# A change to a kernel

A Trainium2 kernel in raw Bass. Each change is traced through the code before it is run; then its result is given, and at the end why.

## The inputs

From the reference program:

~~~python
kernel_name = 'mk_metaformer_d4_conv_nchw384_r4_38385e'
~~~

The reference program's inputs, by name, type and shape:

~~~text
x: float32 [16, 96, 16, 16]
L0_conv_w_large: float32 [96, 1, 13, 13]
L0_conv_w_small: float32 [96, 1, 3, 3]
L0_conv_g_l: float32 [96]
L0_conv_b_l: float32 [96]
L0_conv_m_l: float32 [96]
L0_conv_v_l: float32 [96]
L0_conv_g_s: float32 [96]
L0_conv_b_s: float32 [96]
L0_conv_m_s: float32 [96]
L0_conv_v_s: float32 [96]
L0_conv_g_i: float32 [96]
L0_conv_b_i: float32 [96]
L0_conv_m_i: float32 [96]
L0_conv_v_i: float32 [96]
L0_ffn_gate_w: float32 [96, 4]
L0_ffn_gate_b: float32 [4]
L0_ffn_w1: float32 [4, 96, 384]
L0_ffn_b1: float32 [4, 384]
L0_ffn_w2: float32 [4, 384, 96]
L0_ffn_b2: float32 [4, 96]
L1_conv_Wq: float32 [96, 24]
L1_conv_q_scale: float32 [96]
L1_conv_q_bias: float32 [96]
L1_conv_Wk: float32 [96, 96]
L1_conv_k_scale: float32 [96]
L1_conv_k_bias: float32 [96]
L1_conv_Wv: float32 [192, 96]
L1_conv_v_scale: float32 [192]
L1_conv_v_bias: float32 [192]
L1_conv_Wp: float32 [24, 192]
L1_conv_p_scale: float32 [24]
L1_conv_p_bias: float32 [24]
L1_conv_Wo: float32 [96, 24]
L1_conv_o_scale: float32 [96]
L1_conv_o_bias: float32 [96]
L1_ffn_gate_w: float32 [96, 4]
L1_ffn_gate_b: float32 [4]
L1_ffn_w1: float32 [4, 96, 384]
L1_ffn_b1: float32 [4, 384]
L1_ffn_w2: float32 [4, 384, 96]
L1_ffn_b2: float32 [4, 96]
L2_conv_w_v: float32 [96, 1, 3, 3]
L2_conv_b_v: float32 [96]
L2_conv_w_q: float32 [96, 1, 3, 3]
L2_conv_b_q: float32 [96]
L2_conv_w_k: float32 [96, 1, 3, 3]
L2_conv_b_k: float32 [96]
L2_conv_w_off1: float32 [96, 1, 3, 3]
L2_conv_b_off1: float32 [96]
L2_conv_ln_g: float32 [96]
L2_conv_ln_b: float32 [96]
L2_conv_w_off2: float32 [2, 96]
L2_conv_w_out: float32 [96, 96]
L2_ffn_gate_w: float32 [96, 4]
L2_ffn_gate_b: float32 [4]
L2_ffn_w1: float32 [4, 96, 384]
L2_ffn_b1: float32 [4, 384]
L2_ffn_w2: float32 [4, 384, 96]
L2_ffn_b2: float32 [4, 96]
L3_conv_wq_dw: float32 [96, 1, 3, 3]
L3_conv_wq_bn_g: float32 [96]
L3_conv_wq_bn_b: float32 [96]
L3_conv_wq_bn_m: float32 [96]
L3_conv_wq_bn_v: float32 [96]
L3_conv_wq_pw: float32 [128, 96]
L3_conv_wkv_dw: float32 [96, 1, 3, 3]
L3_conv_wkv_bn_g: float32 [96]
L3_conv_wkv_bn_b: float32 [96]
L3_conv_wkv_bn_m: float32 [96]
L3_conv_wkv_bn_v: float32 [96]
L3_conv_wkv_pw: float32 [256, 96]
L3_conv_wo: float32 [96, 128]
L3_conv_bo: float32 [96]
L3_ffn_W1: float32 [384, 96]
L3_ffn_b1: float32 [384]
L3_ffn_W2: float32 [96, 384]
L3_ffn_b2: float32 [96]
~~~

## The kernel

This version passes the check below. Parts that the changes do not touch are left out, as marked.

~~~python
from contextlib import ExitStack
import numpy as np
import concourse.bass as bass
from concourse import mybir
F32 = mybir.dt.float32
F32R = mybir.dt.float32r
ALU = mybir.AluOpType
ACT = mybir.ActivationFunctionType
AX = mybir.AxisListType
P = 128
C = 96
CB = C + 1
NI = 16
SIDE = 16
PIX = SIDE * SIDE
NT = NI * PIX // P
# ... lines 17 to 19 left out
NG = C // GC
NE, HID = 4, 4 * C
KC = HID // P
GT = 4
GW = GT * P
HEADS, KD, DH = 6, 16, 32
# ... lines 26 to 30 left out
def wait(eng, sem, count):
    if isinstance(count, int) and count <= 0:
        return
    eng.wait_ge(sem, count)
class Chain:
    def __init__(self, eng, sem, start=0):
        self.eng, self.sem, self.start, self.n = eng, sem, start, 0
    def sync(self, ins):
        ins.then_inc(self.sem, 1)
        self.n += 1
        self.eng.wait_ge(self.sem, self.start + self.n)
def layernorm_stats(dve, chain, tiles, stats, mean, var, eps, rows=P):
    n = len(tiles)
    for j, tile in enumerate(tiles):
        last = dve.bn_stats(stats[0:rows, j, :], tile)
    chain.sync(last)
    s = stats[0:rows, 0:n, :]
    dve.tensor_tensor(mean[0:rows, 0:n], s[:, :, 1], s[:, :, 4], ALU.subtract)
    chain.sync(dve.tensor_tensor(var[0:rows, 0:n], s[:, :, 2], s[:, :, 5], ALU.add))
    dve.scalar_tensor_tensor(out=mean[0:rows, 0:n], in0=mean[0:rows, 0:n], scalar=0.25,
                             in1=mean[0:rows, 0:n], op0=ALU.mult, op1=ALU.mult)
    chain.sync(dve.tensor_scalar(var[0:rows, 0:n], var[0:rows, 0:n], 1.0 / C, eps, ALU.mult, ALU.add))
    chain.sync(dve.tensor_tensor(var[0:rows, 0:n], var[0:rows, 0:n], mean[0:rows, 0:n], ALU.add))
def layernorm_apply(dve, chain, tiles, outs, stats, mean, rstd, rows=P):
    n = len(tiles)
    s = stats[0:rows, 0:n, :]
    chain.sync(dve.tensor_tensor(mean[0:rows, 0:n], s[:, :, 1], s[:, :, 4], ALU.add))
    chain.sync(dve.tensor_scalar(mean[0:rows, 0:n], mean[0:rows, 0:n], 0.5, None, ALU.mult))
    for j, (tile, out) in enumerate(zip(tiles, outs)):
        last = dve.tensor_scalar(out, tile, mean[0:rows, j:j + 1], rstd[0:rows, j:j + 1],
                                 ALU.subtract, ALU.mult)
    return last
class Scope:
    def __init__(self, nc, ctx, tag):
        self.nc, self.ctx, self.tag = nc, ctx, tag
    def sb(self, name, shape, dtype=F32):
        return self.ctx.enter_context(self.nc.sbuf_tensor(f"{self.tag}_{name}", shape, dtype))
    def psum(self, name, shape):
        return self.ctx.enter_context(self.nc.psum_tensor(f"{self.tag}_{name}", shape, F32))
    def sem(self, name):
        return self.nc.alloc_semaphore(name=f"{self.tag}_{name}")
# ... lines 72 to 86 left out
class WeightWork:
    def __init__(self, s, T, bank):
        self.T, self.bank = T, bank
        self.w1, self.w2 = T["l3_w1"], T["l3_w2"]
        self.w2f = self.w2[:, :, :].rearrange("p k c -> p (k c)")
        self.ones = s.sb("ones", [P, P])
        self.rs = s.sb("rs", [P, 2, QG])
        self.mu = s.sb("mu", [P, 2, QG])
        self.sg = s.sb("sg", [P, 2, HID])
        self.rs_done, self.mu_in, self.centred, self.signs = (
            s.sem(n) for n in ("rs_done", "mu_in", "centred", "signs"))
# ... lines 98 to 100 left out
        T, rs, mu = self.T, self.rs, self.mu
# ... lines 102 to 120 left out
    def dve_centre(self, dve, chain):
        w1, w2, mu = self.w1, self.w2, self.mu
# ... lines 123 to 138 left out
    def dve_binarise(self, dve, chain):
        w1, w2f, sg = self.w1, self.w2f, self.sg
# ... lines 141 to 145 left out
def l0_conv(nc, T, A):
    with ExitStack() as ctx:
        s = Scope(nc, ctx, "l0c")
        x0 = T["X"]
        xn = s.sb("xn", [P, 2, C, SIDE])
        xt = s.sb("xt", [P, NG, NI, SIDE])
# ... lines 152 to 160 left out
        mhalf = s.sb("mhalf", [P, 3 * NG])
        stats = s.sb("stats", [P, NT, 6])
        mean = s.sb("mean", [P, NT])
        var = s.sb("var", [P, NT])
        rstd = s.sb("rstd", [P, NT])
        conv = s.sb("conv", [P, 2, PIX])
        back = x0[:, :, :].rearrange("p (h x) c -> p h x c", h=2)
        tp = [s.psum(f"tp{i}", [P, 512]) for i in range(2)]
# ... lines 169 to 174 left out
        dve_step, band_done, full_done, xn_done = (s.sem(n) for n in
            ("dve_step", "band_done", "full_done", "xn_done"))
        turned, xt_done, conv_done, conv_out, back_done, back_out = (s.sem(n) for n in
# ... lines 178 to 182 left out
        def _(sp):
# ... lines 184 to 190 left out
        def _(pool):
# ... lines 192 to 201 left out
        def _(act):
# ... lines 203 to 232 left out
        def _(dve):
# ... lines 234 to 281 left out
        def _(pe):
            ident = T["ident"]
# ... lines 284 to 306 left out
            def turn_back(g):
# ... lines 308 to 310 left out
                for h in range(2):
                    last = pe.transpose(bp[g % 2][:, h * P:(h + 1) * P], conv[:, g % 2, h * P:(h + 1) * P],
                                        ident[:, :])
                last.then_inc(back_done, 1)
            conv_group(0)
            for g in range(NG):
                if g + 1 < NG:
                    conv_group(g + 1)
# ... lines 319 to 359 stand in the diff
            with eng.Fori(1, STEPS // 2) as i:
# ... lines 361 to 368 stand in the diff
                for n in range(1, 3):
                    load_expert_weights(sp, T, A, n)
                for h in range(2):
                    half = slice(h * NT // 2, (h + 1) * NT // 2)
                    rows = T["scratch"][h * (NI // 2) * PIX:(h + 1) * (NI // 2) * PIX, :]
                    sp.wait_ge(added, NE * STEPS // 2 * (h + 1))
                    sp.dma_start(rows.rearrange("(p x) c -> p x c", x=SIDE), X[:, half, :]).then_inc(T["stored"][h], 16)
                    sp.wait_ge(T["stored"][h], 16)
# ... lines 377 to 395 stand in the diff
        def _(dve):
# ... lines 397 to 445 stand in the diff
                        x = X[:, GT * g + j, :]
                        last = dve.scalar_tensor_tensor(out=x, in0=b2[:, e, :], scalar=gate[:, p, j, e:e + 1], in1=x,
                                                        op0=ALU.mult, op1=ALU.add)
                    chain.sync(last)
            def expert_sum(g, p, e, chain):
                wait(dve, down_done, NE * g + e + 1)
# ... lines 452 to 456 left out
                dve.sem_inc(added, 1)
            def step(g, p, last):
# ... lines 459 to 466 left out
                if not last:
                    low_of(g + 1, 1 - p)
                    gates_of(g + 1, 1 - p, chain)
                expert_sum(g, p, 2, chain)
# ... lines 471 to 485 stand in the diff
        def _(act):
            def gelus(g, e):
                for k in range(KC):
                    n = e * KC + k
                    if k == 0:
                        wait(act, down_done, NE * (g - 1) + e + 1)
# ... lines 492 to 508 stand in the diff
                gelus(g, 2)
                if not last:
                    turned_out(g + 1, 1 - p)
                gelus(g, 3)
                if not last:
                    gelus(g + 1, 0)
            steps(act, step)
# ... lines 516 to 536 stand in the diff
                    bank = up[n % UPS][:, :]
                    pe.matmul(bank, w1h[:, n, :], xh[:, p, :], start=True, stop=False)
                    pe.matmul(bank, w1l[:, n, :], xh[:, p, :], start=False, stop=False)
                    pe.matmul(bank, w1h[:, n, :], xl[:, p, :], start=False, stop=True).then_inc(up_done, 1)
            def downs(g, e):
                wait(pe, hid_done, NE * KC * g + (e + 1) * KC)
                wait(pe, added, NE * g + e - 1)
                for j in range(GT):
                    for k in range(KC):
                        n = e * KC + k
                        last = pe.matmul(dn[e % 2][:, j * C:(j + 1) * C], hid[:, n, j * P:(j + 1) * P], w2[:, n, :],
                                         start=(k == 0), stop=(k == KC - 1))
# ... lines 549 to 556 stand in the diff
                    downs(g, e - 1)
                    if e == NE - 2 and not last:
                        turn(g + 1)
                if not last:
# ... lines 561 to 569 stand in the diff
    X, ident = T["X"], T["ident"]
    H, NB = HEADS, NI
# ... lines 572 to 575 left out
    with ExitStack() as ctx:
# ... lines 577 to 583 left out
        xn = s.sb("xn", [P, 2, 2, P])
        xi = s.sb("xi", [P, RX, PIX])
        xs = s.sb("xs", [P, RX2, PIX], F32R)
        xl = s.sb("xl", [P, RX2, PIX], F32R)
# ... lines 588 to 597 left out
        stats = s.sb("stats", [P, NT, 6])
        diff = s.sb("diff", [P, NT])
        mean = s.sb("mean", [P, NT])
        var = s.sb("var", [P, NT])
        rstd = s.sb("rstd", [P, NT])
        mhalf = s.sb("mhalf", [P, NT])
# ... lines 604 to 606 left out
        m1, m2, m3 = (s.psum(f"m{i}", [P, 512]) for i in (1, 2, 3))
        unit_bank = (m1, m2, m1)
        names = ("consts", "vs_ones", "w_scaled", "w2_in", "w2_done", "sel_done", "w_high", "w_low", "var_done",
                 "rstd_done", "dve_step", "xn_in", "xn_done", "tok_in", "xi_done", "x_high", "xl_done", "x_low",
# ... lines 611 to 616 stand in the diff
            return 0 <= b < NB
        def operand(kind, b, h):
# ... lines 619 to 622 left out
        def _(pool):
            pool.memset(mhalf[:, :], -0.5).then_inc(S["consts"], 1)
            pool.memset(vs[:, :, :, :], 1.0).then_inc(S["vs_ones"], 1)
            pool.wait_ge(S["consts"], 1)
            def rstd_of(n, part):
                pool.wait_ge(S["var_done"], n + 1)
                pool.tensor_tensor(rstd[:, part], var[:, part], mhalf[:, part], ALU.pow).then_inc(S["rstd_done"], 1)
            rstd_of(0, slice(0, FIRST))
            def twice(b):
                wait(pool, S["xn_in"], b + 1)
                wait(pool, S["x_low"], b - 1)
                pool.tensor_copy(xn[:, b % 2, :, C:CT], xn[:, b % 2, :, C - DS:C]).then_inc(S["xn_done"], 1)
            def tokens_low(b):
                r = b % RX2
                wait(pool, S["x_high"], b + 1)
                pool.tensor_tensor(xl[:, r, :], xi[:, b % RX, :], xs[:, r, :].bitcast(F32), ALU.subtract
                                   ).then_inc(S["xl_done"], 1)
                wait(pool, S["xl_done"], b + 1)
                pool.tensor_copy(xs[C:CT, r, :], xl[C:CT, r, :].bitcast(F32)).then_inc(S["x_low"], 1)
            for st in range(-4, NB):
# ... lines 643 to 646 left out
                if st == -2:
                    pool.wait_ge(S["x_low"], 2)
                    rstd_of(1, slice(FIRST, SECOND))
# ... lines 650 to 655 stand in the diff
            def ln_stats(lo, hi):
                for t in range(lo, hi):
                    last = dve.bn_stats(stats[:, t, :], X[:, t, :])
# ... lines 659 to 668 left out
                dve.sem_inc(S["var_done"], 1)
            def ln_apply(b):
                wait(dve, S["rstd_done"], 1 + (2 * b >= FIRST) + (2 * b >= SECOND))
# ... lines 672 to 741 left out
            for st in range(-2, NB + 2):
# ... lines 743 to 763 left out
                    ln_stats(SECOND, NT)
                if live(st + 1):
# ... lines 766 to 771 stand in the diff
                wait(act, S["tok_in"], b + 1)
                wait(act, S["unit_in"], 3 * (b - RX2 + 1))
                wait(act, S["y_in"], b - RX + 1)
                act.activation(xs[:, b % RX2, :], m3[:, 0:PIX], ACT.Copy)
                act.activation(xi[:, b % RX, :], m3[:, 0:PIX], ACT.Copy).then_inc(S["x_high"], 1)
            def unit_high(b, n):
                wait(act, S["unit_in"], 3 * b + n + 1)
                wait(act, S["unit_done"], 3 * (b - 1) + n + 1)
                act.activation(high[:, n, :], unit_bank[n][:, :], ACT.Copy).then_inc(S["unit_high"], 1)
            def maxima_high(b):
                wait(act, S["nm_in"], b + 1)
                wait(act, S["nm_done"], b)
                act.activation(nmh[:, :], m3[:, 0:PIX], ACT.Copy).then_inc(S["nm_high"], 1)
# ... lines 785 to 805 left out
            act.activation(wh[:, :, :, :].rearrange("p a g n -> p (a g n)"),
                           wqk[:, :, :, :].rearrange("p a g n -> p (a g n)"), ACT.Copy).then_inc(S["w_high"], 1)
            for st in range(-3, NB + 2):
# ... lines 809 to 823 left out
                if live(st - 1):
# ... lines 825 to 830 stand in the diff
                pe.wait_ge(S["w_scaled"], 1)
# ... lines 832 to 835 left out
            def turn_tokens(b):
                wait(pe, S["xn_done"], b + 1)
# ... lines 838 to 842 left out
            def unit(b, n):
                if n == 0:
                    wait(pe, S["w_low"], 1)
                    wait(pe, S["x_low"], b + 1)
                    wait(pe, S["unit_done"], 3 * b)
                elif n == 1:
                    wait(pe, S["added"], b - 3)
                else:
                    wait(pe, S["unit_done"], 3 * b + 1)
# ... lines 852 to 866 left out
            def scores(b, k):
# ... lines 868 to 932 left out
            for st in range(-3, NB + 2):
# ... lines 934 to 943 left out
                if live(st + 1):
                    scores(st + 1, 1)
# ... lines 946 to 951 stand in the diff
                    turn_tokens(st + 3)
# ... lines 953 to 978 left out
def l2_conv(nc, T, A):
    X, ident = T["X"], T["ident"]
    TAPS = KS * KS
    NP = NI // 2
# ... lines 983 to 986 left out
    with ExitStack() as ctx:
# ... lines 988 to 991 left out
        xn = s.sb("xn", [P, 2, 4, C])
# ... lines 993 to 995 left out
        on = s.sb("on", [P, C])
# ... lines 997 to 1005 left out
        at = s.sb("at", [BLK, 2, N3, KPIX])
        oc = s.sb("oc", [C, 2, PIX])
        stats = s.sb("stats", [P, NT, 6])
        diff = s.sb("diff", [P, NT])
        mean = s.sb("mean", [P, NT])
        var = s.sb("var", [P, NT])
        rstd = s.sb("rstd", [P, NT])
        mhalf = s.sb("mhalf", [P, NT])
# ... lines 1014 to 1018 left out
        tp, qp, ky, fp, vp, vb, mix0, mix1 = (s.psum(n, [P, 512]) for n in
# ... lines 1020 to 1024 left out
        names = ("consts", "diag_off", "diag_kq", "tap_done", "var_done", "rstd_done", "dve_step", "xn_done", "turned",
                 "xp_done", "off_in", "off_out", "on_in", "ovar_done", "orstd_done", "on_done", "og_in", "og_out",
# ... lines 1027 to 1032 stand in the diff
        def images(p):
            return xp[:, p % 2, :, :].rearrange("c (i y) x -> c i y x", i=2)
        def make_diag(eng, w):
            return eng.tensor_tensor(diag[:, w, :, :], ident[0:C, 0:C].unsqueeze(1).broadcast_to([C, TAPS, C]),
                                     taps[:, w, :].unsqueeze(2).broadcast_to([C, TAPS, C]), ALU.mult)
        @block.gpsimd
        def _(pool):
            pool.memset(mhalf[:, :], -0.5).then_inc(S["consts"], 1)
            pool.memset(xp[:, :, :, :], 0.0).then_inc(S["consts"], 1)
            pool.wait_ge(S["consts"], 2)
            def rstd_of(n):
                part = slice(*BATCHES[n])
                pool.wait_ge(S["var_done"], n + 1)
                pool.tensor_tensor(rstd[:, part], var[:, part], mhalf[:, part], ALU.pow).then_inc(S["rstd_done"], 1)
            def offsets_rstd(p):
                pool.wait_ge(S["ovar_done"], p + 1)
                pool.tensor_tensor(orstd[:, :], ovar[:, :], mhalf[:, 0:1], ALU.pow).then_inc(S["orstd_done"], 1)
# ... lines 1050 to 1070 left out
            rstd_of(1)
            for p in range(NP):
# ... lines 1073 to 1082 stand in the diff
            def sums(lo, hi):
                for t in range(lo, hi):
                    last = dve.bn_stats(stats[:, t, :], X[:, t, :])
# ... lines 1086 to 1094 left out
            def token_moments(n):
                part = slice(*BATCHES[n])
                moments(stats[:, part, :], diff[:, part], mean[:, part], var[:, part], 1e-6)
                dve.sem_inc(S["var_done"], 1)
            def normalise(p):
                wait(dve, S["rstd_done"], next(n for n, (lo, hi) in enumerate(BATCHES) if 4 * p < hi) + 1)
                wait(dve, S["turned"], p - 1)
# ... lines 1102 to 1150 left out
            for p in range(NP + 2):
# ... lines 1152 to 1169 left out
                if live(p - 1):
                    sampled_out(p - 1, 1)
# ... lines 1172 to 1177 stand in the diff
                wait(act, S["turned"], p + 1)
                wait(act, S["q_in"], p - 1)
                wait(act, S["val_done"], p - 1)
                act.activation(images(p)[:, :, 1:SIDE + 1, 1:SIDE + 1],
                               tp[0:C, :].rearrange("c (i y x) -> c i y x", i=2, x=SIDE), ACT.Copy
                               ).then_inc(S["xp_done"], 1)
            def first_tap(p):
                wait(act, S["xp_done"], p + 1)
                wait(act, S["vt_in"], p - 1)
                act.activation(val[:, p % 2, :, :], xp[:, p % 2, 0:ROWS, 0:SIDE],
                               ACT.Identity, scale=taps[:, 3, 0:1], bias=bias[:, 3:4]).then_inc(S["tap_done"], 1)
# ... lines 1189 to 1221 left out
            def scores_out(p, i):
                wait(act, S["at_in"], 2 * p + i + 1)
                wait(act, S["o_in"], 2 * (p - 1) + i + 1)
                act.activation(at[:, i, :, :].rearrange("p g m -> p (g m)"), mix[i][0:BLK, 0:N3 * KPIX],
                               ACT.Copy, scale=L2_SCALE).then_inc(S["at_out"], 1)
            def outputs_out(p, i):
                wait(act, S["o_in"], 2 * p + i + 1)
                wait(act, S["y_in"], 2 * (p - 1) + i + 1)
                act.activation(oc[:, i, :], mix[i][0:C, N3 * KPIX:N3 * KPIX + PIX], ACT.Copy).then_inc(S["o_out"], 1)
            act.wait_ge(S["consts"], 2)
            tokens_out(0)
            first_tap(0)
            for p in range(NP + 1):
                if live(p):
                    offsets_out(p)
                if live(p - 1):
                    scores_out(p - 1, 0)
# ... lines 1239 to 1244 stand in the diff
                if live(p - 1):
                    outputs_out(p - 1, 0)
                if live(p + 1):
                    tokens_out(p + 1)
                if live(p - 1):
# ... lines 1250 to 1255 stand in the diff
                wait(pe, S["xn_done"], p + 1)
                wait(pe, S["xp_done"], p)
                for t in range(4):
                    ins = pe.transpose(tp[0:C, t * P:(t + 1) * P], xn[:, p % 2, t, :], ident[:, :])
                ins.then_inc(S["turned"], 1)
# ... lines 1261 to 1268 left out
            def conv_offsets(p):
                wait(pe, S["xp_done"], p + 1)
# ... lines 1271 to 1301 left out
            def scores(p, i):
# ... lines 1303 to 1329 left out
            def project(p, i):
                wait(pe, S["o_out"], 2 * p + i + 1)
                wait(pe, S["y_out"], 2 * p + i)
                wait(pe, S["k_out"], min(p + 2, NP))
# ... lines 1334 to 1339 left out
            for p in range(NP + 1):
# ... lines 1341 to 1344 left out
                if live(p - 1):
                    scores(p - 1, 0)
                    scores(p - 1, 1)
                if live(p):
                    turn_offsets(p)
                    if p == 0:
                        pe.wait_ge(S["diag_kq"], 1)
# ... lines 1352 to 1357 stand in the diff
                    sample(p - 1, 0)
                if live(p):
                    turn_back(p)
# ... lines 1361 to 1366 stand in the diff
                if live(p - 1):
                    outputs(p - 1, 0)
                if live(p + 1):
                    turn(p + 1)
# ... lines 1371 to 1383 left out
    d, m, v, st = N["diff"][:, part], N["mean"][:, part], N["var"][:, part], N["stats"][:, part, :]
# ... lines 1385 to 1392 left out
    return eng.tensor_scalar(out, X[:, n, :], N["mean"][:, n:n + 1], N["rstd"][:, n:n + 1], ALU.subtract, ALU.mult)
def l3_conv(nc, T, A):
    X, ident = T["X"], T["ident"]
# ... lines 1396 to 1398 left out
    with ExitStack() as ctx:
# ... lines 1400 to 1408 left out
        xn = s.sb("xn", [P, 2, 2, C])
# ... lines 1410 to 1419 left out
        stats = s.sb("stats", [P, NT, 6])
        diff = s.sb("diff", [P, NT])
        mean = s.sb("mean", [P, NT])
        var = s.sb("var", [P, NT])
        rstd = s.sb("rstd", [P, NT])
        mhalf = s.sb("mhalf", [P, NT])
        tp, qp, qt, kv0, kv1, pp, zp, yp = (s.psum(n, [P, 512]) for n in
# ... lines 1427 to 1431 left out
        S = {n: s.sem(n) for n in names}
# ... lines 1433 to 1436 left out
        def _(pool):
# ... lines 1438 to 1443 left out
                pool.tensor_tensor(rstd[:, part], var[:, part], mhalf[:, part], ALU.pow).then_inc(S["rstd_done"], 1)
# ... lines 1445 to 1467 left out
            N = T["norm"]
# ... lines 1469 to 1471 left out
            pool.tensor_tensor(N["rstd"][:, 0:TG], N["var"][:, 0:TG], N["mhalf"][:, 0:TG], ALU.pow
                               ).then_inc(S["first_rstd"], 1)
        @block.vector
        def _(dve):
# ... lines 1476 to 1489 left out
                dve.sem_inc(S["var_done"], 1)
# ... lines 1491 to 1529 left out
            N = T["norm"]
# ... lines 1531 to 1582 left out
                normalise_tile(dve, N, N["xn"][:, 0, n, :], X, n)
        @block.scalar
        def _(act):
# ... lines 1586 to 1625 left out
        def _(pe):
            def turn(b):
                wait(pe, S["xn_done"], b + 1)
                wait(pe, S["xp_done"], b)
                for t in range(2):
                    ins = pe.transpose(tp[0:C, t * P:(t + 1) * P], xn[:, b % 2, t, :], ident[:, :])
                ins.then_inc(S["turned"], 1)
# ... lines 1633 to 1697 left out
def l3_ffn(nc, T, A, out):
    X, ident = T["X"], T["ident"]
    TOKS = TG * P
# ... lines 1701 to 1703 left out
    with ExitStack() as ctx:
        s = Scope(nc, ctx, "l3f")
        w1, w2, b2 = T["l3_w1"], T["l3_w2"], T["l3_b2"]
        inv_qb = s.sb("inv_qb", [2, P])
        N = T["norm"]
        kv, m0, xn = T["l3_kv"], T["l3_m0"], N["xn"]
        VW = slice(2 * INNER, 2 * INNER + C)
        xt = s.sb("xt", [CB, 2, TOKS])
# ... lines 1712 to 1721 left out
        tp = [s.psum(f"tp{i}", [P, 512]) for i in range(2)]
        dn = [s.psum(f"dn{i}", [P, 512]) for i in range(2)]
        up = [s.psum(f"up{i}", [P, 512]) for i in range(UPS)]
        gp = s.psum("gp", [P, 512])
# ... lines 1726 to 1728 left out
        S = {n: s.sem(n) for n in names}
# ... lines 1730 to 1734 left out
        def _(sp):
# ... lines 1736 to 1743 left out
        def _(pool):
# ... lines 1745 to 1751 left out
                pool.tensor_tensor(N["rstd"][:, part], N["var"][:, part], N["mhalf"][:, part], ALU.pow
                                   ).then_inc(S["pow_done"], 1)
# ... lines 1754 to 1764 left out
        def _(dve):
# ... lines 1766 to 1857 left out
        def _(act):
# ... lines 1859 to 1902 left out
        def _(pe):
# ... lines 1904 to 1910 left out
            def turn(g):
                wait(pe, S["xn_done"], g)
                wait(pe, S["xt_done"], g)
                for j in range(TG):
                    ins = pe.transpose(tp[j // 4][0:C, (j % 4) * P:(j % 4 + 1) * P], xn[:, g % 2, j, :], ident[:, :])
                ins.then_inc(S["turned"], 1)
# ... lines 1917 to 1952 left out
def build(nc, A, out):
    with ExitStack() as ctx:
        s = Scope(nc, ctx, "all")
        T = {"X": s.sb("X", [P, NT, C]), "ident": s.sb("ident", [P, P])}
        T["scratch"] = nc.dram_tensor("conv_scratch", [NT * P, C], F32).ap()
        T["moe"] = [(s.sb(f"w1_{n}", [CB, NE * KC, P]), s.sb(f"w2_{n}", [P, NE * KC, C]),
                     s.sb(f"gw_{n}", [CB, NE]), s.sb(f"b2_{n}", [P, NE, C])) for n in range(3)]
# ... lines 1960 to 1962 left out
        T["late_in"] = s.sem("late_in")
        T["stored"] = [s.sem(f"stored{h}") for h in range(2)]
        T["reread"] = [s.sem(f"reread{h}") for h in range(2)]
# ... lines 1966 to 1978 stand in the diff
            T["norm"] = {"xn": s3.sb("xn", [P, 2, TG, C]), "stats": s3.sb("stats", [P, QG * TG, 6])}
            for name in ("diff", "mean", "var", "rstd", "mhalf", "shift"):
# ... lines 1981 to 1983 left out
def layouts(v):
# ... lines 1985 to 1987 left out
    A = {"ident": np.eye(P, dtype=f)}
# ... lines 1989 to 2007 left out
    for n in range(3):
        g = lambda name: v[f"L{n}_ffn_{name}"]
        w1 = np.concatenate([np.transpose(g("w1"), (1, 0, 2)).reshape(C, NE * HID), g("b1").reshape(1, -1)])
# ... lines 2011 to 2029 left out
    scale = np.ones((P, 2, HEADS * KD), f)
# ... lines 2031 to 2061 left out
    px, py = np.arange(P) % SIDE, np.arange(P) // SIDE
# ... lines 2063 to 2083 left out
    A = {name: nc.dram_tensor(name, a.shape, F32, kind="ExternalInput").ap() for name, a in arrays.items()}
# ... lines 2085 to 2088 left out
~~~

## The check

Each version is built for the chip and then run in the instruction-level simulator with its race detector on. The run must end, and the outputs must be finite and agree with the reference within bounds. A version can fail by a data race, a semaphore race, a deadlock, NaN or inf, wrong values, a read of memory that it has not written, or a refusal by the build. The simulator fills memory that was never written with NaN and refuses most reads of bytes that still belong to an earlier tile.

## Change 1, to the kernel above

~~~diff
--- before.py
+++ after.py
@@ -319,41 +319,128 @@
                 turn_back(g)
                 if g == NG - 4:
                     work.pe_means(pe)
+def choose_experts(dve, chain, F, scores, p, logit_done, gates_read, exp_done, count):
+    wide = lambda a: a.unsqueeze(2).broadcast_to([P, GT, NE])
+    smax, logit, prob, ge, rank, best = F.smax, F.logit, F.prob, F.ge, F.rank, F.gate[:, p, :, :]
+    chain.sync(dve.tensor_reduce(smax[:, :], scores, AX.X, ALU.max))
+    chain.sync(dve.tensor_tensor(logit[:, :, :], scores, wide(smax[:, :]), ALU.subtract))
+    dve.sem_inc(logit_done, 1)
+    dve.sem_inc(gates_read, 1)
+    for e in range(NE):
+        dve.memset(rank[:, :, e], float(NE - 1 - e))
+    wait(dve, exp_done, count)
+    chain.sync(dve.tensor_reduce(smax[:, :], prob[:, :, :], AX.X, ALU.add))
+    chain.sync(dve.reciprocal(smax[:, :], smax[:, :]))
+    chain.sync(dve.tensor_tensor(prob[:, :, :], prob[:, :, :], wide(smax[:, :]), ALU.mult))
+    for d in range(1, NE):
+        last = dve.tensor_tensor(ge[:, d - 1, :, 0:NE - d], prob[:, :, 0:NE - d], prob[:, :, d:NE], ALU.is_ge)
+    chain.sync(last)
+    for d in range(1, NE):
+        ahead = ge[:, d - 1, :, 0:NE - d]
+        last = dve.tensor_tensor(rank[:, :, d:NE], rank[:, :, d:NE], ahead, ALU.add)
+        if d < NE / 2:
+            chain.sync(last)
+        chain.sync(dve.tensor_tensor(rank[:, :, 0:NE - d], rank[:, :, 0:NE - d], ahead, ALU.subtract))
+    chain.sync(dve.scalar_tensor_tensor(
+        out=best.rearrange("p t e -> p (t e)"), in0=rank[:, :, :].rearrange("p t e -> p (t e)"),
+        scalar=2.0, in1=prob[:, :, :].rearrange("p t e -> p (t e)"), op0=ALU.is_lt, op1=ALU.mult))
+    chain.sync(dve.tensor_reduce(smax[:, :], best, AX.X, ALU.add))
+    chain.sync(dve.tensor_scalar(smax[:, :], smax[:, :], 1e-9, None, ALU.add))
+    chain.sync(dve.reciprocal(smax[:, :], smax[:, :]))
+    chain.sync(dve.tensor_tensor(best, best, wide(smax[:, :]), ALU.mult))
+class ExpertFront:
+    def __init__(self, nc, ctx):
+        s = Scope(nc, ctx, "front")
+        self.w1h = s.sb("w1h", [CB, NE * KC, P], F32R)
+        self.w1l = s.sb("w1l", [CB, NE * KC, P], F32R)
+        self.xn = s.sb("xn", [P, GT, C])
+        self.xt = s.sb("xt", [CB, 2, GW])
+        self.xh = s.sb("xh", [CB, 2, GW], F32R)
+        self.xl = s.sb("xl", [CB, 2, GW], F32R)
+        self.stats = s.sb("stats", [P, GT, 6])
+        self.mean, self.var, self.rstd, self.mhalf, self.smax = (s.sb(n, [P, GT]) for n in
+                                                                 ("mean", "var", "rstd", "mhalf", "smax"))
+        self.euler = s.sb("euler", [P, GT * NE])
+        self.logit, self.prob, self.rank = (s.sb(n, [P, GT, NE]) for n in ("logit", "prob", "rank"))
+        self.ge = s.sb("ge", [P, 3, GT, NE])
+        self.gate = s.sb("gate", [P, 2, GT, NE])
+    def begin(self, s, T, layer, tp, gp):
+        self.T, self.tp, self.gp = T, tp, gp
+        self.w1, _, self.gw, _ = T["moe"][layer]
+        self.loaded = T["moe_in"][layer]
+        (self.var_done, self.rstd_done, self.xn_done, self.turned, self.xt_done, self.xl_done, self.w_high, self.w_low,
+         self.gates_in, self.gates_read, self.logit_done, self.exp_done) = (
+            s.sem(f"front_{n}") for n in ("var_done", "rstd_done", "xn_done", "turned", "xt_done", "xl_done", "w_high",
+                                          "w_low", "gates_in", "gates_read", "logit_done", "exp_done"))
+        return self
+    def expert(self, t, e):
+        return t[:, e * KC:(e + 1) * KC, :]
+    def pool_rstd(self, pool):
+        pool.wait_ge(self.var_done, 1)
+        pool.tensor_tensor(self.rstd[:, :], self.var[:, :], self.mhalf[:, :], ALU.pow).then_inc(self.rstd_done, 1)
+    def pool_exp(self, pool):
+        pool.wait_ge(self.logit_done, 1)
+        pool.tensor_tensor(self.prob[:, :, :], self.euler[:, :].rearrange("p (t e) -> p t e", e=NE),
+                           self.logit[:, :, :], ALU.pow).then_inc(self.exp_done, 1)
+    def dve_stats(self, dve, chain):
+        layernorm_stats(dve, chain, [self.T["X"][:, j, :] for j in range(GT)], self.stats, self.mean, self.var, 1e-5)
+        dve.sem_inc(self.var_done, 1)
+    def dve_apply(self, dve, chain):
+        dve.wait_ge(self.rstd_done, 1)
+        layernorm_apply(dve, chain, [self.T["X"][:, j, :] for j in range(GT)], [self.xn[:, j, :] for j in range(GT)],
+                        self.stats, self.mean, self.rstd).then_inc(self.xn_done, 1)
+    def dve_weights(self, dve, e):
+        dve.wait_ge(self.w_high, e + 1)
+        dve.tensor_tensor(self.expert(self.w1l, e), self.expert(self.w1, e), self.expert(self.w1h, e).bitcast(F32),
+                          ALU.subtract).then_inc(self.w_low, 1)
+    def dve_low(self, dve):
+        dve.wait_ge(self.xt_done, 1)
+        dve.tensor_tensor(self.xl[0:C, 0, :], self.xt[0:C, 0, :], self.xh[0:C, 0, :].bitcast(F32), ALU.subtract
+                          ).then_inc(self.xl_done, 1)
+    def dve_gates(self, dve, chain):
+        dve.wait_ge(self.gates_in, 1)
+        choose_experts(dve, chain, self, self.gp.rearrange("p (t e) -> p t e", e=NE), 0, self.logit_done,
+                       self.gates_read, self.exp_done, 1)
+    def act_weights(self, act, e):
+        if e == 0:
+            act.wait_ge(self.loaded, 64)
+        act.activation(self.expert(self.w1h, e), self.expert(self.w1, e), ACT.Copy).then_inc(self.w_high, 1)
+    def act_tokens(self, act):
+        act.wait_ge(self.turned, 1)
+        act.activation(self.xh[0:C, 0, :], self.tp[0:C, :], ACT.Copy)
+        act.activation(self.xt[0:C, 0, :], self.tp[0:C, :], ACT.Copy).then_inc(self.xt_done, 1)
+    def pe_turn(self, pe):
+        pe.wait_ge(self.xn_done, 1)
+        for j in range(GT):
+            last = pe.transpose(self.tp[0:C, j * P:(j + 1) * P], self.xn[:, j, :], self.T["ident"][:, :])
+        last.then_inc(self.turned, 1)
+    def pe_gates(self, pe):
+        pe.wait_ge(self.loaded, 64)
+        pe.wait_ge(self.xt_done, 1)
+        for j in range(GT):
+            last = pe.matmul(self.gp[:, j * NE:(j + 1) * NE], self.xt[:, 0, j * P:(j + 1) * P], self.gw[:, :],
+                             start=True, stop=True)
+        last.then_inc(self.gates_in, 1)
 def moe(nc, T, A, layer):
     w1, w2, gw, b2 = T["moe"][layer]
-    X, ident = T["X"], T["ident"]
+    X, ident, F = T["X"], T["ident"], T["front"]
+    w1h, w1l, xn, xt, xh, xl, gate = F.w1h, F.w1l, F.xn, F.xt, F.xh, F.xl, F.gate
     STEPS = NT // GT
     UPS = 4
     with ExitStack() as ctx:
         s = Scope(nc, ctx, f"moe{layer}")
-        w1h = s.sb("w1h", [CB, NE * KC, P], F32R)
-        w1l = s.sb("w1l", [CB, NE * KC, P], F32R)
-        xn = s.sb("xn", [P, GT, C])
-        xt = s.sb("xt", [CB, 2, GW])
-        xh = s.sb("xh", [CB, 2, GW], F32R)
-        xl = s.sb("xl", [CB, 2, GW], F32R)
         hid = s.sb("hid", [P, NE * KC, GW])
-        stats = s.sb("stats", [P, GT, 6])
-        mean = s.sb("mean", [P, GT])
-        var = s.sb("var", [P, GT])
-        rstd = s.sb("rstd", [P, GT])
-        mhalf = s.sb("mhalf", [P, GT])
-        euler = s.sb("euler", [P, GT * NE])
-        smax = s.sb("smax", [P, GT])
-        logit = s.sb("logit", [P, GT, NE])
-        prob = s.sb("prob", [P, GT, NE])
-        ge = s.sb("ge", [P, 3, GT, NE])
-        rank = s.sb("rank", [P, GT, NE])
-        gate = s.sb("gate", [P, 2, GT, NE])
         up = [s.psum(f"up{i}", [P, 512]) for i in range(UPS)]
         tp = s.psum("tp", [P, 512])
         gp = s.psum("gp", [P, 512])
         dn = [s.psum(f"dn{i}", [P, 512]) for i in range(2)]
+        scores = gp[:, 0:GT * NE]
         names = ("consts", "var_done", "rstd_done", "logit_done", "exp_done", "dve_step", "xn_done", "turned",
-                 "xt_done", "xl_done", "w_high", "w_low", "gates_in", "gates_read", "up_done", "hid_done",
-                 "down_done", "added")
-        (consts, var_done, rstd_done, logit_done, exp_done, dve_step, xn_done, turned, xt_done, xl_done, w_high,
-         w_low, gates_in, gates_read, up_done, hid_done, down_done, added) = (s.sem(n) for n in names)
+                 "xt_done", "xl_done", "gates_in", "gates_read", "up_done", "hid_done", "down_done", "added")
+        (consts, var_done, rstd_done, logit_done, exp_done, dve_step, xn_done, turned, xt_done, xl_done, gates_in,
+         gates_read, up_done, hid_done, down_done, added) = (s.sem(n) for n in names)
+        if layer == 0:
+            F.begin(s, T, 0, tp, scores)
         block = ctx.enter_context(nc.Block())
         def steps(eng, step):
             step(0, 0, False)
@@ -361,8 +448,6 @@
                 step(2 * i - 1, 1, False)
                 step(2 * i, 0, False)
             step(STEPS - 1, 1, True)
-        def expert(t, e):
-            return t[:, e * KC:(e + 1) * KC, :]
         if layer == 0:
             @block.sync
             def _(sp):
@@ -377,19 +462,22 @@
                     sp.dma_start(X[:, half, :], rows.rearrange("(t p) c -> p t c", p=P)).then_inc(T["reread"][h], 16)
         @block.gpsimd
         def _(pool):
-            pool.memset(mhalf[:, :], -0.5)
-            pool.memset(euler[:, :], float(np.e)).then_inc(consts, 1)
-            pool.wait_ge(consts, 1)
-            pool.memset(xt[C:CB, :, :], 1.0).then_inc(consts, 1)
-            pool.wait_ge(consts, 2)
+            if layer == 0:
+                pool.memset(F.mhalf[:, :], -0.5)
+                pool.memset(F.euler[:, :], float(np.e)).then_inc(consts, 1)
+                pool.wait_ge(consts, 1)
+                pool.memset(xt[C:CB, :, :], 1.0).then_inc(consts, 1)
+                pool.wait_ge(consts, 2)
+                F.pool_rstd(pool)
+                F.pool_exp(pool)
             def rstd_of(g):
-                pool.wait_ge(var_done, g + 1)
-                pool.tensor_tensor(rstd[:, :], var[:, :], mhalf[:, :], ALU.pow).then_inc(rstd_done, 1)
+                pool.wait_ge(var_done, g)
+                pool.tensor_tensor(F.rstd[:, :], F.var[:, :], F.mhalf[:, :], ALU.pow).then_inc(rstd_done, 1)
             def exp_of(g):
-                pool.wait_ge(logit_done, g + 1)
-                pool.tensor_tensor(prob[:, :, :], euler[:, :].rearrange("p (t e) -> p t e", e=NE),
-                                   logit[:, :, :], ALU.pow).then_inc(exp_done, 1)
-            with pool.Fori(0, STEPS) as g:
+                pool.wait_ge(logit_done, g)
+                pool.tensor_tensor(F.prob[:, :, :], F.euler[:, :].rearrange("p (t e) -> p t e", e=NE),
+                                   F.logit[:, :, :], ALU.pow).then_inc(exp_done, 1)
+            with pool.Fori(1, STEPS) as g:
                 rstd_of(g)
                 exp_of(g)
         @block.vector
@@ -397,49 +485,21 @@
             STATS, APPLY, GATES = 4, 2, 15
             EACH = STATS + APPLY + GATES + 2 * NE
             def stats_of(g, chain):
-                layernorm_stats(dve, chain, [X[:, GT * g + j, :] for j in range(GT)], stats, mean, var, 1e-5)
+                layernorm_stats(dve, chain, [X[:, GT * g + j, :] for j in range(GT)], F.stats, F.mean, F.var, 1e-5)
                 dve.sem_inc(var_done, 1)
             def apply_of(g, chain):
-                wait(dve, rstd_done, g + 1)
-                wait(dve, turned, g)
+                wait(dve, rstd_done, g)
+                wait(dve, turned, g - 1)
                 layernorm_apply(dve, chain, [X[:, GT * g + j, :] for j in range(GT)],
-                                [xn[:, j, :] for j in range(GT)], stats, mean, rstd).then_inc(xn_done, 1)
+                                [xn[:, j, :] for j in range(GT)], F.stats, F.mean, F.rstd).then_inc(xn_done, 1)
             def low_of(g, p):
-                wait(dve, xt_done, g + 1)
+                wait(dve, xt_done, g)
                 dve.tensor_tensor(xl[0:C, p, :], xt[0:C, p, :], xh[0:C, p, :].bitcast(F32), ALU.subtract
                                   ).then_inc(xl_done, 1)
             def gates_of(g, p, chain):
-                wide = lambda a: a.unsqueeze(2).broadcast_to([P, GT, NE])
-                scores = gp[:, 0:GT * NE].rearrange("p (t e) -> p t e", e=NE)
-                wait(dve, gates_in, g + 1)
-                chain.sync(dve.tensor_reduce(smax[:, :], scores, AX.X, ALU.max))
-                chain.sync(dve.tensor_tensor(logit[:, :, :], scores, wide(smax[:, :]), ALU.subtract))
-                dve.sem_inc(logit_done, 1)
-                dve.sem_inc(gates_read, 1)
-                for e in range(NE):
-                    dve.memset(rank[:, :, e], float(NE - 1 - e))
-                wait(dve, exp_done, g + 1)
-                chain.sync(dve.tensor_reduce(smax[:, :], prob[:, :, :], AX.X, ALU.add))
-                chain.sync(dve.reciprocal(smax[:, :], smax[:, :]))
-                chain.sync(dve.tensor_tensor(prob[:, :, :], prob[:, :, :], wide(smax[:, :]), ALU.mult))
-                for d in range(1, NE):
-                    last = dve.tensor_tensor(ge[:, d - 1, :, 0:NE - d], prob[:, :, 0:NE - d], prob[:, :, d:NE],
-                                             ALU.is_ge)
-                chain.sync(last)
-                for d in range(1, NE):
-                    ahead = ge[:, d - 1, :, 0:NE - d]
-                    last = dve.tensor_tensor(rank[:, :, d:NE], rank[:, :, d:NE], ahead, ALU.add)
-                    if d < NE / 2:
-                        chain.sync(last)
-                    chain.sync(dve.tensor_tensor(rank[:, :, 0:NE - d], rank[:, :, 0:NE - d], ahead, ALU.subtract))
-                best = gate[:, p, :, :]
-                chain.sync(dve.scalar_tensor_tensor(
-                    out=best.rearrange("p t e -> p (t e)"), in0=rank[:, :, :].rearrange("p t e -> p (t e)"),
-                    scalar=2.0, in1=prob[:, :, :].rearrange("p t e -> p (t e)"), op0=ALU.is_lt, op1=ALU.mult))
-                chain.sync(dve.tensor_reduce(smax[:, :], best, AX.X, ALU.add))
-                chain.sync(dve.tensor_scalar(smax[:, :], smax[:, :], 1e-9, None, ALU.add))
-                chain.sync(dve.reciprocal(smax[:, :], smax[:, :]))
-                chain.sync(dve.tensor_tensor(best, best, wide(smax[:, :]), ALU.mult))
+                wait(dve, gates_in, g)
+                choose_experts(dve, chain, F, scores.rearrange("p (t e) -> p t e", e=NE), p, logit_done, gates_read,
+                               exp_done, g)
             def bias_sums(g, p, chain):
                 for e in range(NE):
                     for j in range(GT):
@@ -471,15 +531,15 @@
                 expert_sum(g, p, 3, chain)
                 assert chain.n == (2 * NE if last else EACH), chain.n
             chain = Chain(dve, dve_step)
-            stats_of(0, chain)
-            apply_of(0, chain)
-            for e in range(NE):
-                dve.wait_ge(w_high, e + 1)
-                dve.tensor_tensor(expert(w1l, e), expert(w1, e), expert(w1h, e).bitcast(F32), ALU.subtract
-                                  ).then_inc(w_low, 1)
-                if e == 0:
-                    low_of(0, 0)
-            gates_of(0, 0, chain)
+            if layer == 0:
+                F.dve_stats(dve, chain)
+                F.dve_apply(dve, chain)
+                for e in range(NE):
+                    F.dve_weights(dve, e)
+                    if e == 0:
+                        F.dve_low(dve)
+                F.dve_gates(dve, chain)
+            dve.wait_ge(T["moe_in"][layer], 64)
             base = chain.n
             steps(dve, step)
         @block.scalar
@@ -492,17 +552,17 @@
                     wait(act, up_done, NE * KC * g + n + 1)
                     act.activation(hid[:, n, :], up[n % UPS][:, :], ACT.Gelu).then_inc(hid_done, 1)
             def turned_out(g, p):
-                wait(act, turned, g + 1)
+                wait(act, turned, g)
                 act.activation(xh[0:C, p, :], tp[0:C, :], ACT.Copy)
                 act.activation(xt[0:C, p, :], tp[0:C, :], ACT.Copy).then_inc(xt_done, 1)
-            act.wait_ge(T["moe_in"][layer], 64)
-            act.wait_ge(consts, 2)
-            act.activation(xh[C:CB, :, :], xt[C:CB, :, :], ACT.Copy)
-            act.activation(xl[C:CB, :, :], xt[C:CB, :, :], ACT.Copy, scale=0.0)
-            act.activation(expert(w1h, 0), expert(w1, 0), ACT.Copy).then_inc(w_high, 1)
-            turned_out(0, 0)
-            for e in range(1, NE):
-                act.activation(expert(w1h, e), expert(w1, e), ACT.Copy).then_inc(w_high, 1)
+            if layer == 0:
+                act.wait_ge(consts, 2)
+                act.activation(xh[C:CB, :, :], xt[C:CB, :, :], ACT.Copy)
+                act.activation(xl[C:CB, :, :], xt[C:CB, :, :], ACT.Copy, scale=0.0)
+                F.act_weights(act, 0)
+                F.act_tokens(act)
+                for e in range(1, NE):
+                    F.act_weights(act, e)
             gelus(0, 0)
             def step(g, p, last):
                 gelus(g, 1)
@@ -516,21 +576,21 @@
         @block.tensor
         def _(pe):
             def turn(g):
-                wait(pe, xn_done, g + 1)
-                wait(pe, xt_done, g)
+                wait(pe, xn_done, g)
+                wait(pe, xt_done, g - 1)
                 for j in range(GT):
                     last = pe.transpose(tp[0:C, j * P:(j + 1) * P], xn[:, j, :], ident[:, :])
                 last.then_inc(turned, 1)
             def gates(g, p):
-                wait(pe, xt_done, g + 1)
-                wait(pe, gates_read, g)
+                wait(pe, xt_done, g)
+                wait(pe, gates_read, g - 1)
                 for j in range(GT):
-                    last = pe.matmul(gp[:, j * NE:(j + 1) * NE], xt[:, p, j * P:(j + 1) * P], gw[:, :],
+                    last = pe.matmul(scores[:, j * NE:(j + 1) * NE], xt[:, p, j * P:(j + 1) * P], gw[:, :],
                                      start=True, stop=True)
                 last.then_inc(gates_in, 1)
             def ups(g, p, e):
                 if e == 0:
-                    wait(pe, xl_done, g + 1)
+                    wait(pe, xl_done, g)
                 for k in range(KC):
                     n = e * KC + k
                     wait(pe, hid_done, NE * KC * g + n - UPS + 1)
@@ -549,8 +609,8 @@
                 last.then_inc(down_done, 1)
             def step(g, p, last):
                 for e in range(1, NE):
-                    if isinstance(g, int) and g == 0:
-                        wait(pe, w_low, e + 1)
+                    if layer == 0 and isinstance(g, int) and g == 0:
+                        wait(pe, F.w_low, e + 1)
                     ups(g, p, e)
                     if e == NE - 1 and not last:
                         gates(g + 1, 1 - p)
@@ -561,9 +621,11 @@
                     ups(g + 1, 1 - p, 0)
                 downs(g, NE - 1)
             pe.wait_ge(T["moe_in"][layer], 64)
-            turn(0)
-            gates(0, 0)
-            pe.wait_ge(w_low, 1)
+            if layer == 0:
+                F.pe_turn(pe)
+                F.pe_gates(pe)
+                pe.wait_ge(F.w_low, 1)
+                pe.wait_ge(F.xl_done, 1)
             ups(0, 0, 0)
             steps(pe, step)
 def l1_attention(nc, T, A):
@@ -611,6 +673,7 @@
                  "unit_in", "unit_high", "unit_done", "v_in", "v_done", "scored", "maxed", "spread", "nm_in", "nm_high",
                  "nm_done", "st_in", "exped", "valued", "ro_done", "ht_in", "ht_done", "y_in", "added")
         S = {n: s.sem(n) for n in names}
+        F = T["front"].begin(s, T, 1, m1, m1[:, 0:GT * NE])
         block = ctx.enter_context(nc.Block())
         FIRST, SECOND = 8, NT // 2
         def live(b):
@@ -650,6 +713,11 @@
                 if st == 0:
                     pool.wait_ge(S["x_low"], 4)
                     rstd_of(2, slice(SECOND, NT))
+                if st == 5:
+                    pool.wait_ge(S["x_low"], st + 4)
+                    F.pool_rstd(pool)
+            pool.wait_ge(S["x_low"], NB)
+            F.pool_exp(pool)
         @block.vector
         def _(dve):
             chain = Chain(dve, S["dve_step"])
@@ -766,6 +834,15 @@
                     maxima_low(st + 1)
                 if live(st - 1):
                     add_out(st - 1)
+                if st == 4:
+                    F.dve_stats(dve, chain)
+                if st == 6:
+                    F.dve_apply(dve, chain)
+                if 7 <= st < 7 + NE:
+                    F.dve_weights(dve, st - 7)
+                if st == NB - 2:
+                    F.dve_low(dve)
+                    F.dve_gates(dve, chain)
         @block.scalar
         def _(act):
             def tokens_out(b):
@@ -825,6 +902,10 @@
                     heads_out(st - 1)
                 if live(st + 1):
                     maxima_high(st + 1)
+                if 4 <= st < 4 + NE:
+                    F.act_weights(act, st - 4)
+                if st == NB - 2:
+                    F.act_tokens(act)
         @block.tensor
         def _(pe):
             def fold_mix():
@@ -946,6 +1027,11 @@
                 if live(st + 2):
                     unit(st + 2, 1)
                     value_tokens(st + 2)
+                if st == NB - 2:
+                    pe.wait_ge(S["unit_done"], 3 * NB)
+                    F.pe_turn(pe)
+                if st == NB - 1:
+                    F.pe_gates(pe)
                 if live(st):
                     values(st, 0)
                 if live(st + 3):
@@ -1027,6 +1113,7 @@
                  "pos_in", "th_done", "dist_done", "hat_done", "bil_done", "val_done", "vt_in", "vt_out", "k_in", "k_out",
                  "kb_done", "q_in", "q_out", "at_in", "at_out", "vb_in", "vb_out", "o_in", "o_out", "y_in", "y_out")
         S = {n: s.sem(n) for n in names}
+        F = T["front"].begin(s, T, 2, tp, tp[:, 0:GT * NE])
         block = ctx.enter_context(nc.Block())
         def live(p):
             return 0 <= p < NP
@@ -1073,10 +1160,13 @@
                 offsets_rstd(p)
                 if p in (0, 2):
                     rstd_of(2 + p // 2)
+                if p == 4:
+                    F.pool_rstd(pool)
                 for i in range(2):
                     keys(p, i)
                 for i in range(2):
                     bilinear(p, i)
+            F.pool_exp(pool)
         @block.vector
         def _(dve):
             chain = Chain(dve, S["dve_step"])
@@ -1172,6 +1262,15 @@
                 if p in (0, 2):
                     chain.sync(sums(*BATCHES[2 + p // 2]))
                     token_moments(2 + p // 2)
+                if p == 3:
+                    F.dve_stats(dve, chain)
+                if p == 4:
+                    F.dve_apply(dve, chain)
+                if 3 <= p < NP - 1:
+                    F.dve_weights(dve, p - 3)
+                if p == NP - 1:
+                    F.dve_low(dve)
+                    F.dve_gates(dve, chain)
         @block.scalar
         def _(act):
             def tokens_out(p):
@@ -1239,6 +1338,8 @@
                     scores_out(p - 1, 1)
                 if live(p):
                     keys_out(p)
+                    if p == NP - 1:
+                        F.act_tokens(act)
                     activated(p)
                     hats(p)
                     queries_out(p)
@@ -1250,6 +1351,8 @@
                     outputs_out(p - 1, 1)
                 if live(p + 1):
                     first_tap(p + 1)
+                if 2 <= p < 2 + NE:
+                    F.act_weights(act, p - 2)
         @block.tensor
         def _(pe):
             def turn(p):
@@ -1352,6 +1455,9 @@
                     conv_keys(p)
                 if live(p - 1):
                     turn_values(p - 1)
+                if p == NP - 1:
+                    pe.wait_ge(S["xp_done"], NP)
+                    F.pe_turn(pe)
                 if live(p):
                     conv_queries(p, 0, 4)
                 if live(p - 1):
@@ -1361,6 +1467,8 @@
                     conv_queries(p, 4, 7)
                 if live(p - 1):
                     sample(p - 1, 1)
+                if p == NP - 1:
+                    F.pe_gates(pe)
                 if live(p):
                     positions(p)
                     conv_queries(p, 7, TAPS)
@@ -1966,13 +2074,15 @@
         T["moe_in"] = [s.sem(f"moe_in{n}") for n in range(3)]
         before = nc.snapshot_sems()
         l0_conv(nc, T, A)
-        moe(nc, T, A, 0)
-        l1_attention(nc, T, A)
-        moe(nc, T, A, 1)
-        nc.clear_and_free_semaphores(nc.allocated_since(before))
-        nc.all_engine_barrier()
-        l2_conv(nc, T, A)
-        moe(nc, T, A, 2)
+        with ExitStack() as experts:
+            T["front"] = ExpertFront(nc, experts)
+            moe(nc, T, A, 0)
+            l1_attention(nc, T, A)
+            moe(nc, T, A, 1)
+            nc.clear_and_free_semaphores(nc.allocated_since(before))
+            nc.all_engine_barrier()
+            l2_conv(nc, T, A)
+            moe(nc, T, A, 2)
         with ExitStack() as ctx3:
             s3 = Scope(nc, ctx3, "l3")
             T["l3_kv"], T["l3_m0"] = s3.sb("kv", [P, NT, 2 * INNER + C]), s3.sb("m0", [P, 1])
~~~

### Trace

1. Hunks in order.
- New `choose_experts`: the old `gates_of` body, on `F.smax`, `F.logit`, `F.prob`, `F.ge`, `F.rank`, `F.gate`.
- New `ExpertFront`: holds `w1h`, `w1l`, `xn`, `xt`, `xh`, `xl` and the statistics. `begin` makes twelve semaphores per layer and binds a `tp` and a `gp` bank.
- `moe`: buffers come from `F`. Group 0 front work moves into `if layer == 0`, and counts drop by one (`g + 1` to `g`).
- `moe` Pool loop becomes `Fori(1, STEPS)`. DVE gains a `moe_in` wait.
- `l1_attention`: front for layer 1, both banks on `m1`, with calls at fixed `st`.
- `l2_conv`: front for layer 2 on `tp`, with calls at fixed `p`.
- `build`: an `experts` stack around moe 0 to moe 2.

2. Do the shifted counts in `moe` agree? STEPS = 32/4 = 8. The block's own `var_done` gets its first increment from `stats_of(1)`, so group g brings it to g. Pool runs g = 1..7, waiting for g and bringing `rstd_done` to g. `apply_of(1)` waits `rstd_done` 1, and `turned` 0 is skipped. A middle trip, g = 4, waits `rstd_done` 4 and `turned` 3. The last, g = 7, waits 7 and 6; `step(STEPS - 1, 1, True)` starts no group 8. `logit_done`, `exp_done`, `gates_in`, `gates_read`, `xt_done` and `xl_done` shift the same way. `up_done`, `hid_done`, `down_done` and `added` still count group 0, and their waits are unshifted.

3. With the zero-count waits skipped, what protects group 1 from group 0 in layer 0? `apply_of(1)` overwrites `xn`, which `pe_turn` reads. `F.dve_low` waited `xt_done`, which ACT raises after `turned`, so DVE is behind that read. `turn(1)` overwrites `tp`; PE passed `F.pe_gates`, whose `pe.wait_ge(self.xt_done, 1)` follows ACT's reads of the bank. `gates(1, 1)` overwrites `gp`; it needs `xt_done` 1, hence `xn_done` 1, issued by DVE after `F.dve_gates` had synced its reads of the scores. The chain holds.

4. Constant rows: `xt[C:CB]`, `xh[C:CB]` and `xl[C:CB]` are written only in layer 0. Who writes them before layers 1 and 2? Every later write touches `[0:C, ...]`, and the `experts` stack keeps the buffers allocated through moe 2. `mhalf` and `euler` are likewise never rewritten. In layer 0, ACT waits `consts` 2 before copying the ones, and PE waits `F.xl_done` before `ups(0, 0, 0)`. These bytes are initialised.

5. Weights. In l1, ACT issues `act_weights(0..3)` at st 4..7, the first after `loaded` 64; DVE subtracts at st 7..10 after `w_high` e + 1. In l2, ACT runs p 2..5 and DVE p 3..6. `w1h` and `w1l` were last read by PE in the preceding moe block, which has ended. The consuming moe block begins after the producing block, so dropping `w_low` for layers 1 and 2 loses nothing. `moe_in` is allocated before `before`, so the clear between layers leaves it at 64. Layer 2's front semaphores are made after that clear.

6. Are X tiles 0..3 final when the early statistics read them? In l1, two tiles belong to each image, and `add_out(st - 1)` precedes `F.dve_stats` at st 4, so images 0 to 3 are done and images 0 and 1 cover the tiles. Both are on DVE, with chained operations between. In l2, pair 0 is finished by `sampled_out` and its following work; the exact output add is in left-out lines, but the read comes at the end of p = 3, three trips after pair 0. `dve_apply` at st 6 and p 4 rereads the same tiles. Nothing printed writes them later.

7. Bank `m1` in l1: `unit_bank = (m1, m2, m1)`. `unit(b, 0)` waits only `unit_done` 3b besides its operands, and `unit(b, 2)` waits 3b + 1, so no other user of the bank is guarded there. PE waits `unit_done` 3·16 = 48 before `pe_turn`. That clears all unit readers, provided `unit_done` follows ACT's `unit_high` read, in a left-out line. `pe_gates` then reuses columns 0..15 after ACT's `xt_done`. The Trainium skill's PSUM page makes two engines in one bank and quadrant an error; here the accesses alternate by semaphore.

8. Bank `tp` in l2: `turn(p)` waits `xn_done` and `xp_done` p alone, so ACT's `tokens_out` is the reader. At p = 7 PE waits `xp_done` 8, then runs `pe_turn`. ACT takes it after `keys_out(7)`; `conv_keys(7)` stands earlier on PE. This order cannot block.

9. Can Pool stall? In l1 at st 5 it waits `x_low` 9. The existing waits 2 at st -2 and 4 at st 0 give st + 4, so 9 is its own earlier total. Then `var_done` comes from DVE's st 4. `pool_exp` comes after `x_low` 16, reached at st 12. In l2, Pool at p = 4 first passes `ovar_done` 5, which DVE gives after its p = 3. The `dve_apply` at the end of p = 4 waits for a power that sits ahead of Pool's `keys(4, i)`.

10. Can DVE's stop at the end of l1 st 14 deadlock? It waits `gates_in`, from PE at st 15 before `values(15, 0)`. PE must first pass `values(14, 0)`, the rest of st 14, and the opening of st 15, with no DVE work of st 15. At st 15 `scores(16, ...)` and `unit(17, ...)` are not live, so much of the opening is empty; lines 934 to 943 are left out. PE's wait for `unit_done` 48 stands after `scores(15, 1)`, which itself consumes unit products. No printed line makes a cycle.

11. The l2 counterpart: DVE at the end of p = 7 waits `exp_done`, behind Pool's `keys(7, i)` and `bilinear(7, i)`. PE issues `positions(7)` right after `pe_gates`, and ACT's `activated` and `hats` follow `act_tokens`. DVE's own part of trip 7 lies before its stop. A need for DVE's trip 8 would be a cycle, and no printed line shows one.

12. Space and operands. The front adds about 26 KiB to l1 and l2: 6144·2 + 1536 + 4096·3 bytes plus small tiles. The totals of those phases cannot be formed; the moe phase keeps its size. DVE and ACT read PSUM, while the Pool operations touch only SBUF. The `xn`, `xt` and `gw` shapes match the old code. `expert(...)` has no printed caller left in `moe`. Semaphores rise by about 20 before the clear.

13. Weighing: counts, initialised bytes, bank reuse and weight ordering all close. The riskiest new access is `pe_turn` writing `m1` in l1, closed by `pe.wait_ge(S["unit_done"], 3 * NB)`. The remaining doubts are a cycle through left-out lines at the DVE stops and SBUF room in l1 or l2. The forecast is a pass, with deadlock the next likeliest.

Verdict before the run: it passes the check (chance of passing: 80 in 100).

### Result

The version passed the check.

## Why change 1 passed

A near version failed with a data race:

~~~text
RaceCondition: Serialization hazard (Pool instruction with Q7 core 0 reading SBUF partitions 96-111 then Pool instruction with Q7 core 6 reading SBUF partitions 96-111): the earlier instruction is Pool instruction #61 and engine Pool is only synchronized with Pool instructions through #60 when the current instruction issues; two Q7 cores both reading, or both writing, the same 16 SBUF partitions at the same time can corrupt data and hang the Pool engine (seen on trn2 hardware). Make the Pool engine wait for the earlier instruction's completion before it issues the current one.
Earlier instruction:
[cut]
~~~

From that version to this one:

~~~diff
--- before.py
+++ after.py
@@ -715,5 +715,7 @@
                     rstd_of(2, slice(SECOND, NT))
                 if st == 5:
+                    pool.wait_ge(S["x_low"], st + 4)
                     F.pool_rstd(pool)
+            pool.wait_ge(S["x_low"], NB)
             F.pool_exp(pool)
         @block.vector
~~~

The change could most easily have broken on the Pool queue of `l1_attention`. `tokens_low` ends with `pool.tensor_copy(xs[C:CT, r, :], xl[C:CT, r, :].bitcast(F32))`, whose operands start at partition 96. The cores are counted from the operand's start, so core 0 reads 96-111. `F.pool_rstd` then reads `var` and `mhalf` from partition 0, where core 6 reads 96-111. The message forbids two Q7 cores from reading the same 16 partitions at once. The Trainium skill's GPSIMD page adds that consecutive Pool instructions are no barrier between cores.

`pool.wait_ge(S["x_low"], st + 4)` keeps it right. At st 5 it waits for 9, the total that the existing waits imply (2 at st -2, 4 at st 0), so the latest copy has completed. The `var_done` wait inside `pool_rstd` follows DVE work and does not stand for that copy.

The near version lacks this wait and the one for `NB` before `F.pool_exp`. Its message names core 0, then core 6, on 96-111. The pair is likely the copy and `pool_rstd`: `pool_exp` waits `logit_done`, which already follows `x_low` 16 through PE's unit products and the gate chain. The older `rstd_of` calls at st -2 and st 0 were protected by their own `x_low` waits; `rstd_of(0, ...)` runs before any such copy.

On a chip. No chip run of this version is shown, and a pass in the simulator leaves that open.

The trace in hindsight. The forecast was right. Step 9 came nearest: it quotes the deciding wait and recounts 9 at st 5 and 16 at st 12 correctly, but asks only whether Pool stalls. It never asks what the wait orders, so the overlap of cores was missed, and step 13 ranks `pe_turn` on `m1` as the riskiest access instead. The sums in step 12 recount: 26112 bytes, and a net 20 semaphores. Steps 6, 7, 10 and 11 rested partly on left-out lines. The result settles the doubts about a cycle at the DVE stops, SBUF room, and the completion behind `unit_done`.

To carry over. When a full-partition Pool instruction is added behind a Pool instruction whose operand starts at partition 96, count the Q7 cores from each start partition and check that Pool waits for the earlier completion. A wait on another engine's progress serves only if its chain includes that completion.
